# Modulated self-attention, rotary attention-FFN stack and selective-scan layer over sixteen sequences

A Trainium2 kernel in raw Bass, and a series of changes to it. Each change is traced through the code, then its result is given.

The kernel runs `setup` and then three phases over `NB` = 16 sequences of `NT` = 256 tokens, each phase as one program per engine inside an `nc.Block()`. `setup` transposes and combines weights and builds the modulation table `g.mod`. `phase_a` does one attention layer of 16 heads per trip, `phase_b` runs a software pipeline of front, attention and tail work over `ITEMS` = 96 items, and `phase_c` does the convolution, selective scan and output store. The tensor engine writes the eight PSUM banks in `ps`, the vector and scalar engines read them back to SBUF, Pool does a few SBUF steps such as `ALU.pow`, and DMAs carry inputs and outputs. Inside a phase, explicit semaphores order the engines: in the loops a producer adds a known amount per trip, and a consumer waits for a threshold computed from its trip index.

## The inputs

The reference program's inputs, by name, type and shape:

~~~text
L0_attn_hidden_states: float32 [16, 256, 128]
L0_attn_Wq: float32 [128, 128]
L0_attn_bq: float32 [128]
L0_attn_Wk: float32 [128, 128]
L0_attn_bk: float32 [128]
L0_attn_Wv: float32 [128, 128]
L0_attn_bv: float32 [128]
L0_attn_Wo: float32 [128, 128]
L0_attn_bo: float32 [128]
L0_ffn_Wqkv: float32 [6, 128, 3072]
L0_ffn_q_scale: float32 [6, 64]
L0_ffn_k_scale: float32 [6, 64]
L0_ffn_Wo: float32 [6, 1024, 128]
L0_ffn_ln_g: float32 [6, 128]
L0_ffn_ln_b: float32 [6, 128]
L0_ffn_W1: float32 [6, 128, 682]
L0_ffn_b1: float32 [6, 682]
L0_ffn_W2: float32 [6, 341, 128]
L0_ffn_b2: float32 [6, 128]
L0_c: float32 [16, 128]
L0_wmod: float32 [128, 768]
L1_attn_in_proj_w: float32 [128, 512]
L1_attn_conv_w: float32 [256, 1, 4]
L1_attn_conv_b: float32 [256]
L1_attn_x_proj_w: float32 [256, 96]
L1_attn_dt_proj_w: float32 [64, 256]
L1_attn_dt_proj_b: float32 [256]
L1_attn_A_log: float32 [256, 16]
L1_attn_D_param: float32 [256]
L1_attn_out_proj_w: float32 [256, 128]
L1_ffn_W: float32 [128, 128]
L1_ffn_b: float32 [128]
L1_ffn_lora_down: float32 [4, 100]
L1_ffn_lora_up: float32 [50, 4]
L1_ffn_down_aux: float32 [100, 128]
L1_ffn_up_aux: float32 [128, 50]
L1_c: float32 [16, 128]
L1_wmod: float32 [128, 768]
~~~

## The kernel

This version passes the check below. Parts that the changes do not touch are left out, as marked.

~~~python
from contextlib import ExitStack
import numpy as np
import concourse.bass as bass
from concourse import mybir
F32 = mybir.dt.float32
BF16 = mybir.dt.bfloat16
ALU = mybir.AluOpType
ACT = mybir.ActivationFunctionType
AX = mybir.AxisListType
P = 128
NB, NT = 16, 256
TT = NT // P
H0, D0 = 16, 8
HB, DB = 16, 64
INNER = HB * DB
WIN = 32
DEPTH = 6
FF = 341
FF_CHUNKS = [(0, 128), (128, 128), (256, FF - 256)]
NS, CH, RANK, TAPS = 16, 256, 64, 4
CC = CH // P
XD = RANK + 2 * NS
LN_EPS = 1e-5
KEYS = P + WIN
MASKED = -1e30
def wait(engine, semaphore, value):
    if isinstance(value, int) and value <= 0:
        return
    engine.wait_ge(semaphore, value)
class Store:
    def __init__(self, nc, stack, stage):
        self.nc, self.stack, self.stage = nc, stack, stage
    def sb(self, name, shape, dtype=F32):
        t = self.stack.enter_context(self.nc.sbuf_tensor(f"{self.stage}_{name}", shape, dtype))
        self.__dict__[name] = t
        return t
    def sems(self, names):
        for name in names.split():
            self.__dict__[name] = self.stack.enter_context(self.nc.semaphore(f"{self.stage}_{name}"))
def flat(ap):
    return ap.rearrange("(c p) -> p c", p=P)
def setup(nc, g, d, ps):
    with ExitStack() as stack:
# ... lines 44 to 55 left out
        @block.sync
        def _(sp):
            loads = [(g.ident[:], d.ident), (g.mask_f[:], d.mask), (s.crow[:, 0], d.L0_c), (s.crow[:, 1], d.L1_c),
                     (s.wmod[:, 0], d.L0_wmod), (s.wmod[:, 1], d.L1_wmod)]
            loads += [(s.raw_w[:, i], w) for i, w in enumerate((d.L0_attn_Wq, d.L0_attn_Wk, d.L0_attn_Wv, d.L0_attn_Wo))]
            loads += [(s.Wlin[:], d.L1_ffn_W), (s.rot[:], d.rot),
                      (s.lora_dn[:], d.L1_ffn_lora_down), (s.dn_aux[:], d.L1_ffn_down_aux),
                      (s.lora_up[:], d.L1_ffn_lora_up), (s.up_aux[:], d.L1_ffn_up_aux)]
            for dst, src in loads:
                sp.dma_start(dst, src).then_inc(s.loaded_a, 16)
            sp.wait_ge(s.loaded_a, 16 * len(loads))
        small = [(s.alog[:], d.L1_attn_A_log.rearrange("(c p) n -> p c n", p=P)),
                 (g.bv_row[:], d.L0_attn_bv.rearrange("(a n) -> a n", a=1)),
# ... lines 69 to 84 left out
        def _(act):
            act.wait_ge(s.consts, 1)
            with nc.allow_non_contiguous_dma(reason="vectors laid along partitions, once"):
                for dst, src in small:
                    act.dma_start(dst, src).then_inc(s.loaded_b, 16)
            act.wait_ge(s.loaded_a, 16 * 16)
            nc.scalar.activation(s.sig[:], s.crow[:], ACT.Exp, scale=-1.0).then_inc(s.sig_exp, 1)
            act.wait_ge(s.loaded_b, 16 * len(small))
            nc.scalar.activation(g.A[:], s.alog[:], ACT.Exp).then_inc(s.a_exp, 1)
            act.wait_ge(s.mod_done, 1)
            nc.scalar.activation(s.ga[:], g.mod[:, :, :, 2:6:3], ACT.Abs).then_inc(s.gstep, 1)
        @block.gpsimd
        def _(pool):
            nc.gpsimd.memset(g.lparam[:], 0.0)
            nc.gpsimd.memset(g.bqk[:], 0.0).then_inc(s.consts, 1)
        @block.vector
        def _(dve):
            count = [0]
            def link(ins):
                count[0] += 1
                ins.then_inc(s.chain, 1)
                dve.wait_ge(s.chain, count[0])
            nc.vector.memset(g.ones_row[:], 1.0)
            nc.vector.memset(g.neg_half[:], -0.5)
            link(nc.vector.memset(g.wqk_pad[:], 0.0))
            dve.wait_ge(s.loaded_a, 16 * 16)
            nc.vector.tensor_copy(g.ident_bf[:], g.ident[:])
            nc.vector.tensor_copy(g.mask_bf[:], g.mask_f[:])
            dve.wait_ge(s.sig_exp, 1)
            link(nc.vector.tensor_scalar_add(s.sig[:], s.sig[:], 1.0))
            link(nc.vector.reciprocal(s.sig[:], s.sig[:]))
            nc.vector.tensor_tensor(s.sig[:], s.sig[:], s.crow[:], ALU.mult).then_inc(s.sig_done, 1)
            dve.wait_ge(s.wt_full, 1)
            for i in range(2):
                nc.vector.tensor_copy(g.wqk_pad[:, i].rearrange("p (h e) -> p h e", e=32)[:, :, 0:D0],
                                      ps[:, 1, i * P:(i + 1) * P].rearrange("p (h e) -> p h e", e=D0))
            nc.vector.tensor_copy(g.wvT[:], ps[:, 1, 2 * P:3 * P])
            nc.vector.tensor_copy(g.woT[:], ps[:, 1, 3 * P:4 * P])
            nc.vector.tensor_copy(s.dnT[:], ps[0:100, 2, 0:4])
            nc.vector.tensor_copy(s.upT[:], ps[0:4, 2, 128:178])
            nc.vector.tensor_copy(s.uaT[:], ps[0:50, 2, 256:384])
            nc.vector.tensor_copy(g.wlinT[:], ps[:, 2, 384:512]).then_inc(s.wt_done, 1)
            dve.wait_ge(s.lora_full, 1)
            nc.vector.tensor_copy(s.t1[:], ps[0:4, 3, 0:P]).then_inc(s.lora_done, 1)
            dve.wait_ge(s.lora_full, 2)
            nc.vector.tensor_copy(s.t2[:], ps[0:50, 4, 0:P]).then_inc(s.lora_done, 1)
            dve.wait_ge(s.lora_full, 3)
            nc.vector.tensor_tensor(g.wlinT[:], g.wlinT[:], ps[:, 5, 0:P], ALU.add)
            dve.wait_ge(s.scT_full, 1)
            nc.vector.tensor_copy(s.scT[:], ps[:, 0, 0:2 * NB].rearrange("p (l b) -> p l b", l=2)).then_inc(s.scT_done, 1)
            dve.wait_ge(s.mod_full, 1)
            nc.vector.tensor_copy(g.mod[:], ps[:, 6, 0:12 * NB].rearrange("p (l j b) -> p l b j", l=2, j=6)).then_inc(s.mod_done, 1)
            dve.wait_ge(s.gstep, 1)
            gates = g.mod[:, :, :, 2:6:3]
            nc.vector.tensor_scalar(s.gb[:], gates, 0.0, 2.0, ALU.is_ge, ALU.mult)
            link(nc.vector.tensor_scalar_max(s.ga[:], s.ga[:], 0.25))
            link(nc.vector.tensor_scalar_add(s.gb[:], s.gb[:], -1.0))
            link(nc.vector.tensor_tensor(gates, s.ga[:], s.gb[:], ALU.mult))
            scales = g.mod[:, :, :, 1:6:3]
# ... lines 144 to 158 left out
        def _(pe):
            pe.wait_ge(s.loaded_a, 16 * 16)
            for i in range(4):
                nc.tensor.transpose(ps[:, 1, i * P:(i + 1) * P], s.raw_w[:, i], g.ident[:])
            nc.tensor.transpose(ps[0:100, 2, 0:4], s.lora_dn[:], g.ident[0:4, 0:4])
            nc.tensor.transpose(ps[0:4, 2, 128:178], s.lora_up[:], g.ident[0:50, 0:50])
            nc.tensor.transpose(ps[0:50, 2, 256:384], s.up_aux[:], g.ident[:])
            nc.tensor.transpose(ps[:, 2, 384:512], s.Wlin[:], g.ident[:]).then_inc(s.wt_full, 1)
            pe.wait_ge(s.wt_done, 1)
            nc.tensor.matmul(ps[0:4, 3, 0:P], s.dnT[:], s.dn_aux[:], start=True, stop=True).then_inc(s.lora_full, 1)
            pe.wait_ge(s.lora_done, 1)
            nc.tensor.matmul(ps[0:50, 4, 0:P], s.upT[:], s.t1[:], start=True, stop=True).then_inc(s.lora_full, 1)
            pe.wait_ge(s.lora_done, 2)
            nc.tensor.matmul(ps[:, 5, 0:P], s.t2[:], s.uaT[:], start=True, stop=True).then_inc(s.lora_full, 1)
            pe.wait_ge(s.sig_done, 1)
            for l in range(2):
                last = nc.tensor.transpose(ps[:, 0, l * NB:(l + 1) * NB], s.sig[:, l], g.ident[0:NB, 0:NB])
            last.then_inc(s.scT_full, 1)
            pe.wait_ge(s.scT_done, 1)
            for l in range(2):
                for j in range(6):
                    k = (l * 6 + j) * NB
                    last = nc.tensor.matmul(ps[:, 6, k:k + NB], s.wmod[:, l, j * P:(j + 1) * P], s.scT[:, l],
                                            start=True, stop=True)
            last.then_inc(s.mod_full, 1)
def layernorm_sb(s, pre):
    for name, shape in (("st", [P, TT, 6]), ("mv", [P, TT, 2]), ("var", [P, TT]), ("rstd", [P, TT]), ("xn", [P, TT, P])):
        s.sb(pre + name, shape)
    s.sems(" ".join(pre + x for x in ("stats", "aggr", "vready", "rready", "normed")))
def layernorm_stats(nc, dve, s, pre, src, n):
    v = s.__dict__
    st, mv, var = (v[pre + x] for x in ("st", "mv", "var"))
    for tt in range(TT):
        last = nc.vector.bn_stats(st[:, tt], src[:, tt])
    last.then_inc(v[pre + "stats"], 1)
    dve.wait_ge(v[pre + "stats"], n + 1)
    nc.vector.memset(var[:], LN_EPS)
    for tt in range(TT):
        last = nc.vector.bn_aggr(mv[:, tt], st[:, tt])
    last.then_inc(v[pre + "aggr"], 1)
    dve.wait_ge(v[pre + "aggr"], n + 1)
    nc.vector.tensor_tensor(var[:], mv[:, :, 1], var[:], ALU.add).then_inc(v[pre + "vready"], 1)
def layernorm_apply(nc, dve, s, pre, src, n):
    v = s.__dict__
    mv, rstd, xn = (v[pre + x] for x in ("mv", "rstd", "xn"))
    dve.wait_ge(v[pre + "rready"], n + 1)
    for tt in range(TT):
        last = nc.vector.tensor_scalar(xn[:, tt], src[:, tt], mv[:, tt, 0:1], rstd[:, tt:tt + 1], ALU.subtract, ALU.mult)
    last.then_inc(v[pre + "normed"], 1)
def layernorm_pool(nc, pool, s, g, pre, n):
    v = s.__dict__
    pool.wait_ge(v[pre + "vready"], n + 1)
    nc.gpsimd.tensor_tensor(v[pre + "rstd"][:], v[pre + "var"][:], g.neg_half[:, 0:TT], ALU.pow).then_inc(v[pre + "rready"], 1)
def phase_a(nc, g, d, ps):
    with ExitStack() as stack:
        s = Store(nc, stack, "a")
        s.sb("xtok", [P, TT, P]); s.sb("xTs", [P, NT]); s.sb("hT", [P, NT]); s.sb("md", [P, 6])
        s.sb("qT", [P, 4, NT]); s.sb("kT", [P, 4, NT]); s.sb("V", [P, TT, P])
        s.sb("nm", [P, H0, TT]); s.sb("ssum", [P, H0, TT]); s.sb("rinv", [P, H0, TT])
        s.sb("Pr", [P, 3, TT, NT]); s.sb("PT", [P, 2, TT, NT])
        s.sb("o", [P, TT, H0, D0]); s.sb("oT", [P, NT]); s.sb("tmp", [P, NT]); s.sb("x2s", [P, NT]); s.sb("x2tok", [P, TT, P])
        layernorm_sb(s, "l1"); layernorm_sb(s, "l2")
        s.sems("x_in md_ready hx_full xT_done hT_ready qk_full qk_ready v_full v_ready s_done max_done exp_done"
               " t_done pt_ready pv_done rinv_ready o_ready oT_full oT_ready proj_full tmp_ready x2s_ready"
               " x2_full x2tok_ready h2_full seq_done x2_kept")
        block = stack.enter_context(nc.Block())
        S_BANK, PT_BANK, QK_BANK = (1, 2, 3), (4, 5), (7, 4)
        @block.sync
        def _(sp):
            sp.dma_start(s.xtok[:], d.L0_attn_hidden_states[0].rearrange("(t p) e -> p t e", p=P)).then_inc(s.x_in, 16)
            with sp.Fori(1, NB) as n:
                sp.wait_ge(s.xT_done, n)
                sp.wait_ge(s.l1normed, n)
                sp.dma_start(s.xtok[:], d.L0_attn_hidden_states[bass.ds(n, 1)].rearrange("b (t p) e -> p (b t) e", p=P)).then_inc(s.x_in, 16)
        @block.vector
        def _(dve):
            with dve.Fori(0, NB) as n:
                dve.wait_ge(s.seq_done, n + 1)
                nc.vector.tensor_scalar_mul(s.md[:], g.mod[:, 0, bass.ds(n, 1), :].rearrange("p a k -> p (a k)"), 1.0).then_inc(s.md_ready, 1)
                dve.wait_ge(s.x_in, 16 * n + 16)
                layernorm_stats(nc, dve, s, "l1", s.xtok, n)
                layernorm_apply(nc, dve, s, "l1", s.xtok, n)
                dve.wait_ge(s.hx_full, n + 1)
                nc.vector.tensor_copy(s.xTs[:], ps[:, 0, NT:2 * NT]).then_inc(s.xT_done, 1)
                dve.wait_ge(s.v_full, n + 1)
                nc.vector.tensor_copy(s.V[:], ps[:, 5, 0:NT].rearrange("p (t e) -> p t e", t=TT)).then_inc(s.v_ready, 1)
                for h in range(H0 + 1):
                    if h < H0:
                        dve.wait_ge(s.s_done, H0 * n + h + 1)
                        nc.vector.tensor_reduce(s.nm[:, h], ps[:, S_BANK[h % 3]].rearrange("p (t k) -> p t k", t=TT),
                                                AX.X, ALU.max, negate=True).then_inc(s.max_done, 1)
                    if h >= 1:
                        k = h - 1
                        dve.wait_ge(s.t_done, H0 * n + k + 1)
                        if k >= 2:
                            dve.wait_ge(s.pv_done, H0 * n + k - 1)
                        nc.vector.tensor_copy(s.PT[:, k % 2], ps[:, PT_BANK[k % 2]].rearrange("p (t k) -> p t k", t=TT)).then_inc(s.pt_ready, 1)
                nc.vector.reciprocal(s.rinv[:], s.ssum[:]).then_inc(s.rinv_ready, 1)
                dve.wait_ge(s.rinv_ready, n + 1)
                dve.wait_ge(s.pv_done, H0 * n + H0)
                for tt in range(TT):
                    last = nc.vector.tensor_tensor(s.o[:, tt], ps[:, 6, tt * P:(tt + 1) * P].rearrange("p (h e) -> p h e", e=D0),
                                                   s.rinv[:, :, tt:tt + 1].broadcast_to((P, H0, D0)), ALU.mult)
                last.then_inc(s.o_ready, 1)
                dve.wait_ge(s.proj_full, n + 1)
                nc.vector.tensor_scalar(s.tmp[:], ps[:, 7, 0:NT], g.bo[:], s.md[:, 2:3], ALU.add, ALU.mult).then_inc(s.tmp_ready, 1)
                dve.wait_ge(s.tmp_ready, n + 1)
                nc.vector.tensor_tensor(s.x2s[:], s.tmp[:], s.xTs[:], ALU.add).then_inc(s.x2s_ready, 1)
                dve.wait_ge(s.x2_full, n + 1)
                nc.vector.tensor_copy(s.x2tok[:], ps[:, 0, 0:NT].rearrange("p (t e) -> p t e", t=TT)).then_inc(s.x2tok_ready, 1)
                dve.wait_ge(s.x2tok_ready, n + 1)
                layernorm_stats(nc, dve, s, "l2", s.x2tok, n)
                layernorm_apply(nc, dve, s, "l2", s.x2tok, n)
        @block.gpsimd
        def _(pool):
            with pool.Fori(0, NB) as n:
                layernorm_pool(nc, pool, s, g, "l1", n)
                pool.wait_ge(s.x2s_ready, n + 1)
                nc.gpsimd.tensor_copy(g.x2T[:, bass.ds(n * NT, NT)], s.x2s[:]).then_inc(s.x2_kept, 1)
                layernorm_pool(nc, pool, s, g, "l2", n)
        @block.scalar
        def _(act):
            act.sem_inc(s.seq_done, 1)
            with act.Fori(0, NB) as n:
                act.wait_ge(s.xT_done, n + 1)
                act.wait_ge(s.md_ready, n + 1)
                nc.scalar.activation(s.hT[:], ps[:, 0, 0:NT], ACT.Identity, bias=s.md[:, 0:1], scale=s.md[:, 1:2]).then_inc(s.hT_ready, 1)
                for grp in range(4):
                    act.wait_ge(s.qk_full, 4 * n + grp + 1)
                    bank = QK_BANK[grp % 2]
                    nc.scalar.activation(s.qT[:, grp], ps[:, bank, 0:NT], ACT.Identity, bias=g.bqk[:, 0, grp:grp + 1], scale=float(D0) ** -0.5)
                    nc.scalar.activation(s.kT[:, grp], ps[:, bank, NT:2 * NT], ACT.Identity, bias=g.bqk[:, 1, grp:grp + 1]).then_inc(s.qk_ready, 1)
                for h in range(H0):
                    act.wait_ge(s.max_done, H0 * n + h + 1)
                    if h >= 3:
                        act.wait_ge(s.t_done, H0 * n + h - 2)
                    for tt in range(TT):
                        last = nc.scalar.activation(s.Pr[:, h % 3, tt], ps[:, S_BANK[h % 3], tt * NT:(tt + 1) * NT], ACT.Exp,
                                                    bias=s.nm[:, h, tt:tt + 1], accum_out=s.ssum[:, h, tt:tt + 1])
                    last.then_inc(s.exp_done, 1)
                act.wait_ge(s.oT_full, n + 1)
                nc.scalar.activation(s.oT[:], ps[:, 0, 0:NT], ACT.Copy).then_inc(s.oT_ready, 1)
                act.wait_ge(s.h2_full, n + 1)
                nc.scalar.activation(g.xT[:, bass.ds(n * NT, NT)], ps[:, 0, NT:2 * NT], ACT.Identity,
                                     bias=s.md[:, 3:4], scale=s.md[:, 4:5]).then_inc(s.seq_done, 1)
        @block.tensor
        def _(pe):
            with pe.Fori(0, NB) as n:
                pe.wait_ge(s.l1normed, n + 1)
                for tt in range(TT):
                    nc.tensor.transpose(ps[:, 0, tt * P:(tt + 1) * P], s.l1xn[:, tt], g.ident[:])
                    last = nc.tensor.transpose(ps[:, 0, NT + tt * P:NT + (tt + 1) * P], s.xtok[:, tt], g.ident[:])
                last.then_inc(s.hx_full, 1)
                pe.wait_ge(s.hT_ready, n + 1)
                for grp in range(4):
# ... lines 314 to 369 left out
ITEMS = DEPTH * NB
SLOTS = HB + 3
PIECES = 6 * TT
QK_PIECES = 4 * TT
NORM_SLOT = {6: 0, 13: 1}
TRANSPOSE_SLOT = {7: 0, 8: 1, 9: 2, 10: 3, 14: 4, 16: 5, 17: 6, 18: 7}
POWER_SLOT = {3: 0, 9: 1}
OUT_SLOT = {0: 0, 1: 1, 2: 2, 3: 3}
WO_SLOT, RES_SLOT, XT_SLOT, STATS_SLOT, NORMED_SLOT, XN_SLOT = 4, 5, 6, 7, 8, 9
# ... lines 379 to 394 left out
def spare_base(n):
    only_front, both, only_tail = (len(spare_uses(*x)) for x in ((True, False), (True, True), (False, True)))
    if isinstance(n, int) and n <= 0:
        return only_front * (n + 1)
    if isinstance(n, int) and n == ITEMS:
        return 2 * only_front + both * (ITEMS - 2) + only_tail
    return 2 * only_front + both * (n - 1)
def phase_b(nc, g, d, ps):
    with ExitStack() as stack:
# ... lines 404 to 422 left out
        S_BANK, F_BANK, T_BANK, PV_BANK, SPARE = (0, 1, 2), (3, 4), 5, 6, 7
        ONE = slice(3 * P - KEYS, 3 * P)
# ... lines 425 to 435 left out
        def qk_count(j):
            return j // 6 * 4 + min(j % 6, 4)
        @block.sync
        def _(sp):
            def load_qkv(l):
                sp.dma_start(s.Wqkv[:], d.L0_ffn_Wqkv[l]).then_inc(s.wqkv_in, 16)
            def load_rest(l):
                sp.dma_start(s.Wo[:], d.L0_ffn_Wo[l].rearrange("(c p) n -> p c n", p=P)).then_inc(s.wo_in, 16)
                sp.dma_start(s.W1[:], d.L0_ffn_W1[l]).then_inc(s.w12_in, 16)
                sp.dma_start(s.W2[:, 0:2], d.L0_ffn_W2[l, 0:2 * P].rearrange("(c p) n -> p c n", p=P)).then_inc(s.w12_in, 16)
                sp.dma_start(s.W2[0:FF - 2 * P, 2], d.L0_ffn_W2[l, 2 * P:FF]).then_inc(s.w12_in, 16)
            load_qkv(0)
            load_rest(0)
            for l in range(1, DEPTH):
                sp.wait_ge(s.proj_done, PIECES * NB * l)
                load_qkv(l)
                sp.wait_ge(s.x_ready, NB * l + NB)
                load_rest(l)
            sp.wait_ge(s.wqkv_in, 16 * DEPTH)
            sp.wait_ge(s.wo_in, 16 * DEPTH)
            sp.wait_ge(s.w12_in, 48 * DEPTH)
        @block.tensor
        def _(pe):
            def body(n, odd, front, attn, tail):
# ... lines 460 to 462 left out
                def take_spare(use):
                    wait(pe, s.spare_free, spare[use])
                for slot in range(SLOTS):
# ... lines 466 to 476 left out
                    if front and slot < PIECES:
                        j, tt, c = slot, slot // 6, slot % 6
                        if j == 0:
                            pe.wait_ge(s.xs_ready, f + 1)
                            pe.wait_ge(s.wqkv_in, 16 * (f // NB) + 16)
                        wait(pe, s.act_front, PIECES * f + j - 1)
                        if j >= 2:
                            wait(pe, s.dve_uv, QK_PIECES * f + qk_count(j - 1))
                        nc.tensor.matmul(ps[:, F_BANK[j % 2]], s.xs[:, pf, tt * P:(tt + 1) * P], s.Wqkv[:, c * 512:(c + 1) * 512],
                                         start=True, stop=True).then_inc(s.proj_done, 1)
                    if attn and 2 <= slot < HB + 2:
                        k = slot - 2
# ... lines 489 to 537 left out
                    if attn and slot >= 3:
                        k = slot - 3
                        pe.wait_ge(s.pt_ready, HB * a + k + 1)
                        if k == 0:
                            pe.wait_ge(s.act_front, PIECES * a + PIECES)
                        if k % 4 == 0:
                            wait(pe, s.onorm, 4 * a + k // 4)
# ... lines 545 to 561 left out
        def _(act):
            act.wait_ge(s.zeroed, 1)
            def body(n, odd, front, attn, tail):
# ... lines 565 to 567 left out
                for slot in range(SLOTS):
                    if front and slot < PIECES:
                        j, tt, c = slot, slot // 6, slot % 6
                        act.wait_ge(s.proj_done, PIECES * f + j + 1)
                        if c < 4:
                            jq = 4 * tt + c
                            wait(act, s.dve_red, QK_PIECES * f + jq - 1)
                            nc.scalar.activation(s.sq[:, jq % 2], ps[:, F_BANK[j % 2]], ACT.Square).then_inc(s.act_front, 1)
                        else:
                            if j == 4:
                                wait(act, s.pv_done, HB * (f - 1))
                            nc.scalar.activation(s.V[:, pf, tt, (c - 4) * 512:(c - 3) * 512], ps[:, F_BANK[j % 2]],
                                                 ACT.Copy).then_inc(s.act_front, 1)
                    if attn and 2 <= slot < HB + 2:
                        k = slot - 2
# ... lines 583 to 594 left out
                    if tail:
# ... lines 596 to 600 left out
                        if slot == XN_SLOT:
                            act.wait_ge(s.spare_full, spare[("xn", 0)] + 1)
                            act.wait_ge(s.lp_ready, t + 1)
                            nc.scalar.activation(s.xnT[:], ps[:, SPARE, 0:NT], ACT.Identity, bias=s.lp[:, 1:2],
                                                 scale=s.lp[:, 0:1]).then_inc(s.spare_free, 1)
                        if slot == GELU_SLOT:
                            act.wait_ge(s.spare_free, spare[("w1", 2)] + 1)
# ... lines 608 to 618 left out
        def _(dve):
# ... lines 620 to 622 left out
            dve.wait_ge(s.zeroed, 1)
            dve.sem_inc(s.x_ready, NB)
            lower, upper = slice(0, P // 2), slice(P // 2, P)
            def body(n, odd, front, attn, tail):
                f, a, t = n + 1, n, n - 1
                pf = 1 - odd
                spare = spare_index(n, front, tail)
                if front:
                    src, lf = (f % NB) * NT, f // NB
                    if not isinstance(n, int):
                        src, lf = dve.snap(src), dve.snap(lf)
                    dve.wait_ge(s.x_ready, f + 1)
                    wait(dve, s.proj_done, PIECES * (f - 1))
                    nc.vector.tensor_scalar_mul(s.xs[lower, pf], g.xT[lower, bass.ds(src, NT)], 1.0)
                    nc.vector.tensor_scalar_mul(s.xs[upper, pf, 1:NT], g.xT[upper, bass.ds(src, NT - 1)], 1.0).then_inc(s.xs_ready, 1)
                if tail:
                    dst, lt = (t % NB) * NT, t // NB
                    if not isinstance(n, int):
                        dst, lt = dve.snap(dst), dve.snap(lt)
                    x_lower, x_upper, x_all = g.xT[lower, bass.ds(dst, NT)], g.xT[upper, bass.ds(dst, NT - 1)], g.xT[:, bass.ds(dst, NT)]
                    nc.vector.tensor_scalar_mul(s.lp[:], g.lparam[:, bass.ds(lt, 1), :].rearrange("p a k -> p (a k)"), 1.0).then_inc(s.lp_ready, 1)
                for slot in range(SLOTS):
                    if attn and slot < HB:
                        h = slot
                        dve.wait_ge(s.s_done, HB * a + h + 1)
                        nc.vector.tensor_reduce(s.nm[:, h], ps[:, S_BANK[h % 3], 0:TT * KEYS].rearrange("p (t k) -> p t k", t=TT),
                                                AX.X, ALU.max, negate=True).then_inc(s.max_done, 1)
                    if front and slot < PIECES and slot % 6 < 4:
                        j, tt, c = slot, slot // 6, slot % 6
                        jq, which = 4 * tt + c, c // 2
                        dve.wait_ge(s.act_front, PIECES * f + j + 1)
                        if j == 0:
                            wait(dve, s.spare_full, spare_base(n))
                        wait(dve, s.pool_add, QK_PIECES * f + jq - 1)
                        raw = ps[:, F_BANK[j % 2]].rearrange("p (h z e) -> p h z e", z=2, e=DB // 2)
                        turned = s.vt[:, jq % 2].rearrange("p (h z e) -> p h z e", z=2, e=DB // 2)
                        sin = g.rotab[:, bass.ds(lf, 1), 2 * which + 1, tt]
                        nc.vector.tensor_tensor(s.w[:, tt, c * 512:(c + 1) * 512].rearrange("p (h e) -> p h e", e=DB),
                                                ps[:, F_BANK[j % 2]].rearrange("p (h e) -> p h e", e=DB),
                                                g.rotab[:, bass.ds(lf, 1), 2 * which, tt].broadcast_to((P, 8, DB)), ALU.mult)
                        for z in range(2):
                            last = nc.vector.tensor_tensor(turned[:, :, z], raw[:, :, 1 - z],
                                                           sin[:, :, z * (DB // 2):(z + 1) * (DB // 2)].broadcast_to((P, 8, DB // 2)), ALU.mult)
                        last.then_inc(s.dve_uv, 1)
                        nc.vector.tensor_reduce(s.ss[:, tt, c * 8:(c + 1) * 8], s.sq[:, jq % 2].rearrange("p (h e) -> p h e", e=DB),
                                                AX.X, ALU.add).then_inc(s.dve_red, 1)
                        if c == 3:
                            dve.wait_ge(s.dve_red, QK_PIECES * f + 4 * tt + 4)
                            nc.vector.tensor_scalar_max(s.ssm[:, tt], s.ss[:, tt], 1e-24).then_inc(s.clamp_done, 1)
                    if tail:
                        if slot == RES_SLOT:
                            dve.wait_ge(s.spare_full, spare[("wo", 0)] + 1)
                            nc.vector.tensor_tensor(x_all, ps[:, SPARE, 0:NT], x_all, ALU.add).then_inc(s.spare_free, 1)
                            dve.wait_ge(s.spare_free, spare[("wo", 0)] + 1)
                            nc.vector.tensor_scalar_mul(s.xs2[lower], x_lower, 1.0)
                            nc.vector.tensor_scalar_mul(s.xs2[upper, 1:NT], x_upper, 1.0).then_inc(s.shifted, 1)
                        if slot == STATS_SLOT:
                            dve.wait_ge(s.spare_full, spare[("xt", 0)] + 1)
                            nc.vector.tensor_copy(s.xtok[:], ps[:, SPARE, 0:NT].rearrange("p (t e) -> p t e", t=TT)).then_inc(s.spare_free, 1)
                            dve.wait_ge(s.spare_free, spare[("xt", 0)] + 1)
                            layernorm_stats(nc, dve, s, "ff", s.xtok, t)
                        if slot == NORMED_SLOT:
                            layernorm_apply(nc, dve, s, "ff", s.xtok, t)
                        if slot in W1_SLOT:
# ... lines 687 to 689 left out
                            nc.vector.tensor_scalar_add(s.hgate[0:width, c], ps[0:width, SPARE, NT:2 * NT], s.lp[0:width, 6 + c:7 + c])
                            nc.vector.tensor_scalar_add(s.ha[0:width, c], ps[0:width, SPARE, 0:NT], s.lp[0:width, 3 + c:4 + c]).then_inc(s.spare_free, 1)
                        if slot == END_SLOT:
                            dve.wait_ge(s.spare_full, spare[("w2", 0)] + 1)
                            nc.vector.scalar_tensor_tensor(out=x_all, in0=ps[:, SPARE, 0:NT], scalar=s.lp[:, 2:3], in1=x_all,
                                                           op0=ALU.add, op1=ALU.add).then_inc(s.spare_free, 1)
                            dve.wait_ge(s.spare_free, spare[("w2", 0)] + 1)
                            dve.sem_inc(s.x_ready, 1)
# ... lines 698 to 719 left out
        def _(pool):
            def body(n, odd, front, attn, tail):
                f, t = n + 1, n - 1
                for slot in range(SLOTS):
                    if front and slot < PIECES and slot % 6 < 4:
                        tt, c = slot // 6, slot % 6
                        jq = 4 * tt + c
                        pool.wait_ge(s.dve_uv, QK_PIECES * f + jq + 1)
                        rows = s.w[:, tt, c * 512:(c + 1) * 512]
                        nc.gpsimd.tensor_tensor(rows, rows, s.vt[:, jq % 2], ALU.add).then_inc(s.pool_add, 1)
                    if front and slot in POWER_SLOT:
                        tt = POWER_SLOT[slot]
                        pool.wait_ge(s.clamp_done, TT * f + tt + 1)
                        nc.gpsimd.tensor_tensor(s.rn[:, tt], s.ssm[:, tt], g.neg_half[:], ALU.pow).then_inc(s.pool_r, 1)
                    if tail and slot == STATS_SLOT:
                        layernorm_pool(nc, pool, s, g, "ff", t)
                    if tail and slot == GELU_SLOT:
                        pool.wait_ge(s.gelu_done, t + 1)
                        nc.gpsimd.tensor_tensor(s.hg[:], s.ha[:], s.gl[:], ALU.mult).then_inc(s.hg_ready, 1)
            program(pool, body)
def phase_c(nc, g, d, ps, out):
    with ExitStack() as stack:
# ... lines 742 to 751 left out
        s.sems("w_in zeroed md_ready x3_ready x3_full x3tok_ready h_full hT_ready in_full res_ready xp_ready conv_step h_ready xd_full xd_ready"
               " dl_full zb_ready abs_done exp_done sp_done delta_ready du_ready dA_ready b_full bu_ready scan_done c_full yc_ready y_full"
               " y1_ready y_ready op_full x4_ready x4_full x4tok_ready h2_full hT2_ready lin_full tmp_ready x5_ready out_full xout_ready stored")
        block = stack.enter_context(nc.Block())
        PAIRS = NS // 2
        B_BANK, C_BANK, Y_BANK = (4, 5), (6, 7), 2
        @block.sync
        def _(sp):
            for dst, src in ((s.Win[:], d.L1_attn_in_proj_w), (s.Wx[:], d.L1_attn_x_proj_w.rearrange("(c p) n -> p c n", p=P)),
                             (s.Wdt[:], d.L1_attn_dt_proj_w), (s.Wout[:], d.L1_attn_out_proj_w.rearrange("(c p) n -> p c n", p=P)),
                             (s.sel[:], d.sel)):
                sp.dma_start(dst, src).then_inc(s.w_in, 16)
            with sp.Fori(0, NB) as n:
                sp.wait_ge(s.xout_ready, n + 2)
                sp.dma_start(out[bass.ds(n, 1)].rearrange("b (t p) e -> p (b t) e", p=P), s.xout[:]).then_inc(s.stored, 16)
            sp.wait_ge(s.stored, 16 * NB + 16)
        @block.vector
        def _(dve):
            nc.vector.memset(s.dA[:], 0.0)
            nc.vector.memset(s.xp[:], 0.0).then_inc(s.zeroed, 1)
            dve.wait_ge(s.zeroed, 1)
            with dve.Fori(0, NB) as n:
                at = dve.snap(n * NT)
                dve.wait_ge(s.xout_ready, n + 1)
                nc.vector.tensor_scalar_mul(s.md0[:], g.mod[:, 0, bass.ds(n, 1), :].rearrange("p a k -> p (a k)"), 1.0)
                nc.vector.tensor_scalar_mul(s.md[:], g.mod[:, 1, bass.ds(n, 1), :].rearrange("p a k -> p (a k)"), 1.0).then_inc(s.md_ready, 1)
                dve.wait_ge(s.md_ready, n + 1)
                nc.vector.scalar_tensor_tensor(out=s.x3T[:], in0=g.xT[:, bass.ds(at, NT)], scalar=s.md0[:, 5:6], in1=g.x2T[:, bass.ds(at, NT)],
                                               op0=ALU.mult, op1=ALU.add).then_inc(s.x3_ready, 1)
                dve.wait_ge(s.x3_full, n + 1)
                nc.vector.tensor_copy(s.x3tok[:], ps[:, 0, 0:NT].rearrange("p (t e) -> p t e", t=TT)).then_inc(s.x3tok_ready, 1)
                dve.wait_ge(s.x3tok_ready, n + 1)
                layernorm_stats(nc, dve, s, "l1", s.x3tok, n)
# ... lines 785 to 803 left out
                dve.wait_ge(s.sp_done, n + 1)
                nc.vector.scalar_tensor_tensor(out=s.delta[:], in0=s.zb[:], scalar=0.0, in1=s.za[:], op0=ALU.max, op1=ALU.add).then_inc(s.delta_ready, 1)
                dve.wait_ge(s.delta_ready, n + 1)
                nc.vector.tensor_tensor(s.du[:], s.delta[:], s.h[:], ALU.mult).then_inc(s.du_ready, 1)
# ... lines 808 to 837 left out
                nc.vector.scalar_tensor_tensor(out=s.x4T[:], in0=ps[:, 0, 0:NT], scalar=s.md[:, 2:3], in1=s.x3T[:],
                                               op0=ALU.mult, op1=ALU.add).then_inc(s.x4_ready, 1)
                dve.wait_ge(s.x4_full, n + 1)
                nc.vector.tensor_copy(s.x4tok[:], ps[:, 1, 0:NT].rearrange("p (t e) -> p t e", t=TT)).then_inc(s.x4tok_ready, 1)
# ... lines 842 to 844 left out
                dve.wait_ge(s.lin_full, n + 1)
                nc.vector.tensor_scalar(s.tmp[:], ps[:, 0, 0:NT], g.blin[:], s.md[:, 5:6], ALU.add, ALU.mult).then_inc(s.tmp_ready, 1)
                dve.wait_ge(s.tmp_ready, n + 1)
                nc.vector.tensor_tensor(s.x5T[:], s.tmp[:], s.x4T[:], ALU.add).then_inc(s.x5_ready, 1)
        @block.gpsimd
        def _(pool):
            with pool.Fori(0, NB) as n:
                layernorm_pool(nc, pool, s, g, "l1", n)
                layernorm_pool(nc, pool, s, g, "l2", n)
        @block.scalar
        def _(act):
            act.wait_ge(s.zeroed, 1)
            act.sem_inc(s.xout_ready, 1)
            act.sem_inc(s.stored, 16)
            with act.Fori(0, NB) as n:
                act.wait_ge(s.h_full, n + 1)
                act.wait_ge(s.md_ready, n + 1)
                nc.scalar.activation(s.hT[:], ps[:, 0, NT:2 * NT], ACT.Identity, bias=s.md[:, 0:1], scale=s.md[:, 1:2]).then_inc(s.hT_ready, 1)
                act.wait_ge(s.in_full, n + 1)
                nc.scalar.activation(s.sr[:], ps[:, 3].rearrange("p (c t) -> p c t", c=CC), ACT.Silu).then_inc(s.res_ready, 1)
                act.wait_ge(s.conv_step, TAPS * n + TAPS)
                nc.scalar.activation(s.h[:], s.cv[:], ACT.Silu).then_inc(s.h_ready, 1)
                act.wait_ge(s.zb_ready, n + 1)
                nc.scalar.activation(s.za[:], s.zb[:], ACT.Abs).then_inc(s.abs_done, 1)
                act.wait_ge(s.abs_done, n + 1)
                nc.scalar.activation(s.za[:], s.za[:], ACT.Exp, scale=-1.0).then_inc(s.exp_done, 1)
                act.wait_ge(s.exp_done, n + 1)
                nc.scalar.activation(s.za[:], s.za[:], ACT.Ln, bias=1.0).then_inc(s.sp_done, 1)
                act.wait_ge(s.delta_ready, n + 1)
                for c in range(CC):
                    for i in range(NS):
                        last = nc.scalar.activation(s.dA[:, c, i, 1:NT], s.delta[:, c, 1:NT], ACT.Exp, scale=g.A[:, c, i:i + 1])
                    last.then_inc(s.dA_ready, 1)
                act.wait_ge(s.h2_full, n + 1)
                nc.scalar.activation(s.hT2[:], ps[:, 1, NT:2 * NT], ACT.Identity, bias=s.md[:, 3:4], scale=s.md[:, 4:5]).then_inc(s.hT2_ready, 1)
                act.wait_ge(s.out_full, n + 1)
                act.wait_ge(s.stored, 16 * n + 16)
                nc.scalar.activation(s.xout[:], ps[:, 0, NT:2 * NT].rearrange("p (t e) -> p t e", t=TT), ACT.Copy).then_inc(s.xout_ready, 1)
        @block.tensor
        def _(pe):
            pe.wait_ge(s.w_in, 16 * 5)
            with pe.Fori(0, NB) as n:
                pe.wait_ge(s.x3_ready, n + 1)
                for tt in range(TT):
                    last = nc.tensor.transpose(ps[:, 0, tt * P:(tt + 1) * P], s.x3T[:, tt * P:(tt + 1) * P], g.ident[:])
                last.then_inc(s.x3_full, 1)
                pe.wait_ge(s.l1normed, n + 1)
                for tt in range(TT):
                    last = nc.tensor.transpose(ps[:, 0, NT + tt * P:NT + (tt + 1) * P], s.l1xn[:, tt], g.ident[:])
                last.then_inc(s.h_full, 1)
                pe.wait_ge(s.hT_ready, n + 1)
                for c in range(2 * CC):
                    bank = 1 if c < CC else 3
                    last = nc.tensor.matmul(ps[:, bank, c % CC * NT:(c % CC + 1) * NT], s.Win[:, c * P:(c + 1) * P], s.hT[:], start=True, stop=True)
                last.then_inc(s.in_full, 1)
                pe.wait_ge(s.h_ready, n + 1)
                for c in range(CC):
                    last = nc.tensor.matmul(ps[0:XD, 2, 0:NT], s.Wx[:, c], s.h[:, c], start=c == 0, stop=c == CC - 1)
                last.then_inc(s.xd_full, 1)
                pe.wait_ge(s.xd_ready, n + 1)
                pe.wait_ge(s.res_ready, n + 1)
                for c in range(CC):
                    last = nc.tensor.matmul(ps[:, 3, c * NT:(c + 1) * NT], s.Wdt[:, c * P:(c + 1) * P], s.xd[0:RANK], start=True, stop=True)
                last.then_inc(s.dl_full, 1)
                for which, banks, used, full in ((0, B_BANK, s.bu_ready, s.b_full), (1, C_BANK, s.yc_ready, s.c_full)):
                    for i in range(PAIRS):
                        if i >= 2:
                            pe.wait_ge(used, PAIRS * n + i - 1)
                        for k in range(2):
                            last = nc.tensor.matmul(ps[:, banks[i % 2], k * NT:(k + 1) * NT], s.sel[:, which * NS + 2 * i + k], s.xd[:], start=True, stop=True)
                        last.then_inc(full, 1)
                for i in range(NS):
                    pe.wait_ge(s.yc_ready, PAIRS * n + i // 2 + 1)
                    last = nc.tensor.matmul(ps[:, Y_BANK], g.ident[:], s.bu[:, :, i], start=i == 0, stop=i == NS - 1)
                last.then_inc(s.y_full, 1)
                pe.wait_ge(s.y_ready, n + 1)
                for c in range(CC):
                    last = nc.tensor.matmul(ps[:, 0, 0:NT], s.Wout[:, c], s.y[:, c], start=c == 0, stop=c == CC - 1)
                last.then_inc(s.op_full, 1)
                pe.wait_ge(s.x4_ready, n + 1)
                for tt in range(TT):
                    last = nc.tensor.transpose(ps[:, 1, tt * P:(tt + 1) * P], s.x4T[:, tt * P:(tt + 1) * P], g.ident[:])
                last.then_inc(s.x4_full, 1)
                pe.wait_ge(s.l2normed, n + 1)
                for tt in range(TT):
                    last = nc.tensor.transpose(ps[:, 1, NT + tt * P:NT + (tt + 1) * P], s.l2xn[:, tt], g.ident[:])
                last.then_inc(s.h2_full, 1)
                pe.wait_ge(s.hT2_ready, n + 1)
                nc.tensor.matmul(ps[:, 0, 0:NT], g.wlinT[:], s.hT2[:], start=True, stop=True).then_inc(s.lin_full, 1)
                pe.wait_ge(s.x5_ready, n + 1)
                for tt in range(TT):
                    last = nc.tensor.transpose(ps[:, 0, NT + tt * P:NT + (tt + 1) * P], s.x5T[:, tt * P:(tt + 1) * P], g.ident[:])
                last.then_inc(s.out_full, 1)
INPUTS = ["L0_attn_hidden_states", "L0_attn_Wq", "L0_attn_bq", "L0_attn_Wk", "L0_attn_bk", "L0_attn_Wv", "L0_attn_bv",
# ... lines 939 to 945 left out
def build(nc, d, out):
    with ExitStack() as stack:
# ... lines 948 to 957 left out
        ps = stack.enter_context(nc.psum_tensor("ps", [P, 8, 512], F32))
# ... lines 959 to 983 left out
def kernel(**inputs):
# ... lines 985 to 990 left out
    for name, a in given.items():
        arrays["in_" + name] = a
        d.__dict__[name] = nc.dram_tensor("in_" + name, a.shape, mybir.dt.from_np(a.dtype), kind="ExternalInput").ap()
    out = nc.dram_tensor("out", (NB, NT, P), F32, kind="ExternalOutput").ap()
# ... lines 995 to 998 left out
~~~

## The check

Each version is built for the chip and then run in the instruction-level simulator with its race detector on. The run must end, and the outputs must be finite and agree with the reference within bounds. A version can fail by a data race (a PSUM bank conflict among them), a semaphore race, a deadlock, NaN or inf, wrong values, a read of memory that it has not written, or a refusal by the build. The simulator fills memory that was never written with NaN and refuses most reads of bytes that still belong to an earlier tile.

## Change 1, to the kernel above

~~~diff
--- before.py
+++ after.py
@@ -233,7 +233,7 @@
         @block.vector
         def _(dve):
             with dve.Fori(0, NB) as n:
-                dve.wait_ge(s.seq_done, n + 1)
+                dve.wait_ge(s.seq_done, n)
                 nc.vector.tensor_scalar_mul(s.md[:], g.mod[:, 0, bass.ds(n, 1), :].rearrange("p a k -> p (a k)"), 1.0).then_inc(s.md_ready, 1)
                 dve.wait_ge(s.x_in, 16 * n + 16)
                 layernorm_stats(nc, dve, s, "l1", s.xtok, n)
@@ -278,7 +278,6 @@
                 layernorm_pool(nc, pool, s, g, "l2", n)
         @block.scalar
         def _(act):
-            act.sem_inc(s.seq_done, 1)
             with act.Fori(0, NB) as n:
                 act.wait_ge(s.xT_done, n + 1)
                 act.wait_ge(s.md_ready, n + 1)
@@ -762,9 +761,9 @@
                              (s.sel[:], d.sel)):
                 sp.dma_start(dst, src).then_inc(s.w_in, 16)
             with sp.Fori(0, NB) as n:
-                sp.wait_ge(s.xout_ready, n + 2)
+                sp.wait_ge(s.xout_ready, n + 1)
                 sp.dma_start(out[bass.ds(n, 1)].rearrange("b (t p) e -> p (b t) e", p=P), s.xout[:]).then_inc(s.stored, 16)
-            sp.wait_ge(s.stored, 16 * NB + 16)
+            sp.wait_ge(s.stored, 16 * NB)
         @block.vector
         def _(dve):
             nc.vector.memset(s.dA[:], 0.0)
@@ -772,7 +771,7 @@
             dve.wait_ge(s.zeroed, 1)
             with dve.Fori(0, NB) as n:
                 at = dve.snap(n * NT)
-                dve.wait_ge(s.xout_ready, n + 1)
+                dve.wait_ge(s.xout_ready, n)
                 nc.vector.tensor_scalar_mul(s.md0[:], g.mod[:, 0, bass.ds(n, 1), :].rearrange("p a k -> p (a k)"), 1.0)
                 nc.vector.tensor_scalar_mul(s.md[:], g.mod[:, 1, bass.ds(n, 1), :].rearrange("p a k -> p (a k)"), 1.0).then_inc(s.md_ready, 1)
                 dve.wait_ge(s.md_ready, n + 1)
@@ -854,8 +853,6 @@
         @block.scalar
         def _(act):
             act.wait_ge(s.zeroed, 1)
-            act.sem_inc(s.xout_ready, 1)
-            act.sem_inc(s.stored, 16)
             with act.Fori(0, NB) as n:
                 act.wait_ge(s.h_full, n + 1)
                 act.wait_ge(s.md_ready, n + 1)
@@ -878,7 +875,7 @@
                 act.wait_ge(s.h2_full, n + 1)
                 nc.scalar.activation(s.hT2[:], ps[:, 1, NT:2 * NT], ACT.Identity, bias=s.md[:, 3:4], scale=s.md[:, 4:5]).then_inc(s.hT2_ready, 1)
                 act.wait_ge(s.out_full, n + 1)
-                act.wait_ge(s.stored, 16 * n + 16)
+                act.wait_ge(s.stored, 16 * n)
                 nc.scalar.activation(s.xout[:], ps[:, 0, NT:2 * NT].rearrange("p (t e) -> p t e", t=TT), ACT.Copy).then_inc(s.xout_ready, 1)
         @block.tensor
         def _(pe):
~~~

The change removes the scalar engine's initial increments of `s.seq_done`, `s.xout_ready` and `s.stored`, and lowers the shown waits on them by the same amount. Two things are to be checked: whether every wait on these three semaphores matches a count starting at zero, and whether `s.md`, `s.md0` and `s.xout` are still rewritten only after the previous sequence's readers finish.

All three counts now begin at zero. In `phase_a` the last activation of each trip raises `s.seq_done` by 1, and the vector engine asks for `n`: 0 first, then one per finished sequence. In `phase_c` the activation filling `s.xout` raises `s.xout_ready` by 1; the vector engine asks for `n` and the store of sequence `n` for `n + 1`. Each store adds 16 to `s.stored`; the scalar engine asks for `16 * n`, and the closing `16 * NB` = 256 is exactly 16 stores.

`phase_a` reads `s.md` in two activations, the second of which raises `s.seq_done`, and in the vector step awaited through `s.tmp_ready`. The Trainium skill's PSUM page states that the scalar queue is strict FIFO, so a count of `n` covers them all. In `phase_c` the `s.hT` and `s.hT2` activations precede the `s.xout` one in that queue. The vector reads of `s.md0` and `s.md` feed `s.x3_ready`, `s.x4_ready` and `s.x5_ready`, which the tensor engine awaits before `s.out_full`. `s.xout` is rewritten on trip `n` after `n` complete stores.

Verdict: it passes the check.

Result: the version passed the check.

## Change 2, on top of change 1

~~~diff
--- before.py
+++ after.py
@@ -192,12 +192,11 @@
         last = nc.vector.bn_stats(st[:, tt], src[:, tt])
     last.then_inc(v[pre + "stats"], 1)
     dve.wait_ge(v[pre + "stats"], n + 1)
-    nc.vector.memset(var[:], LN_EPS)
     for tt in range(TT):
         last = nc.vector.bn_aggr(mv[:, tt], st[:, tt])
     last.then_inc(v[pre + "aggr"], 1)
     dve.wait_ge(v[pre + "aggr"], n + 1)
-    nc.vector.tensor_tensor(var[:], mv[:, :, 1], var[:], ALU.add).then_inc(v[pre + "vready"], 1)
+    nc.vector.tensor_scalar_add(var[:], mv[:, :, 1], LN_EPS).then_inc(v[pre + "vready"], 1)
 def layernorm_apply(nc, dve, s, pre, src, n):
     v = s.__dict__
     mv, rstd, xn = (v[pre + x] for x in ("mv", "rstd", "xn"))
@@ -225,8 +224,7 @@
         S_BANK, PT_BANK, QK_BANK = (1, 2, 3), (4, 5), (7, 4)
         @block.sync
         def _(sp):
-            sp.dma_start(s.xtok[:], d.L0_attn_hidden_states[0].rearrange("(t p) e -> p t e", p=P)).then_inc(s.x_in, 16)
-            with sp.Fori(1, NB) as n:
+            with sp.Fori(0, NB) as n:
                 sp.wait_ge(s.xT_done, n)
                 sp.wait_ge(s.l1normed, n)
                 sp.dma_start(s.xtok[:], d.L0_attn_hidden_states[bass.ds(n, 1)].rearrange("b (t p) e -> p (b t) e", p=P)).then_inc(s.x_in, 16)
~~~

The change replaces the `LN_EPS` memset and `tensor_tensor` add in `layernorm_stats` with one `tensor_scalar_add`, and folds the first `s.xtok` load into the sync loop. Two things are to be checked: whether `var` is written only after `bn_aggr` has filled `mv` and the Pool engine has read the previous `var`, and whether the loop's waits admit the load at `n` = 0.

`mv` is filled by two `bn_aggr` instructions, the second raising `aggr`, and `dve.wait_ge(v[pre + "aggr"], n + 1)` still stands ahead of the new `tensor_scalar_add`. That instruction reads `mv[:, :, 1]` and writes `var`, both [128, 2], so the sum is again variance plus `LN_EPS`, and it carries the one `vready` increment Pool waits for.

Pool's `ALU.pow` reads `var` and raises `rready`; `layernorm_apply` waits for `rready` at `n + 1`. In `phase_a` the apply follows its stats directly on the vector engine, and in `phase_b` it sits in slot 8 after slot 7. In `phase_c` `s.xout_ready` at `n` depends on the tensor engine having passed `s.l1normed` and `s.l2normed` at `n`, which only `layernorm_apply` raises. The next write of `var` therefore follows Pool's read everywhere.

In the sync loop, trip 0 has both thresholds at 0 and loads sequence 0. Trip `n` needs `s.xT_done` and `s.l1normed` at `n`, after the transposes and the apply of sequence `n - 1`. Sixteen loads of 16 counts match `16 * n + 16`.

Verdict: it passes the check.

Result: the version passed the check.

## Change 3, on top of change 1

~~~diff
--- before.py
+++ after.py
@@ -225,8 +225,7 @@
         S_BANK, PT_BANK, QK_BANK = (1, 2, 3), (4, 5), (7, 4)
         @block.sync
         def _(sp):
-            sp.dma_start(s.xtok[:], d.L0_attn_hidden_states[0].rearrange("(t p) e -> p t e", p=P)).then_inc(s.x_in, 16)
-            with sp.Fori(1, NB) as n:
+            with sp.Fori(0, NB) as n:
                 sp.wait_ge(s.xT_done, n)
                 sp.wait_ge(s.l1normed, n)
                 sp.dma_start(s.xtok[:], d.L0_attn_hidden_states[bass.ds(n, 1)].rearrange("b (t p) e -> p (b t) e", p=P)).then_inc(s.x_in, 16)
@@ -853,6 +852,8 @@
         @block.scalar
         def _(act):
             act.wait_ge(s.zeroed, 1)
+            act.sem_inc(s.xout_ready, 1)
+            act.sem_inc(s.stored, 16)
             with act.Fori(0, NB) as n:
                 act.wait_ge(s.h_full, n + 1)
                 act.wait_ge(s.md_ready, n + 1)
~~~

The change folds the first `s.xtok` load into the sync loop and adds initial scalar-engine increments of `s.xout_ready` and `s.stored` in `phase_c`. Two things are to be checked: whether the load at `n` = 0 can issue before `s.xT_done` and `s.l1normed` are incremented, and whether the thresholds on `s.xout_ready` and `s.stored` order each write of `s.xout` against its store.

In the sync loop of `phase_a`, trip 0 asks `s.xT_done` and `s.l1normed` for 0, which zero counts satisfy, so sequence 0 loads. Trip `n` asks both for `n`, which come after the transposes and the apply on sequence `n - 1`. This place holds.

In `phase_c` the version it starts from counts from zero: the store of sequence `n` waits for `sp.wait_ge(s.xout_ready, n + 1)`. Now `act.sem_inc(s.xout_ready, 1)` runs as soon as `s.zeroed` is raised by the second memset. The count is 1 with no sequence computed, so the store on trip 0 passes its threshold of 1 and reads `s.xout`. The first write of `s.xout` is the scalar activation behind `s.out_full` at 1, the end of a whole sequence. The store reads bytes that `phase_c` has not yet written; a chip would send stale data to `out`.

Other thresholds slip too: `16 * n` on `s.stored` is met one store early, and the vector engine's `n` on `s.xout_ready` one sequence early. Both matter only from trip 1.

Verdict: it reads memory that it has not written, or goes out of bounds.

Result: the version read memory that it had not written, or went out of bounds.

~~~text
RuntimeError: Attempt to read data for sbuf tensor c_xout (id: 137) accessed memory that's potentially conflicting with
  - b_o (line 34, 
~~~

## Change 4, on top of change 2

~~~diff
--- before.py
+++ after.py
@@ -114,6 +114,8 @@
             link(nc.vector.tensor_scalar_add(s.sig[:], s.sig[:], 1.0))
             link(nc.vector.reciprocal(s.sig[:], s.sig[:]))
             nc.vector.tensor_tensor(s.sig[:], s.sig[:], s.crow[:], ALU.mult).then_inc(s.sig_done, 1)
+            dve.wait_ge(s.scT_full, 1)
+            nc.vector.tensor_copy(s.scT[:], ps[:, 0, 0:2 * NB].rearrange("p (l b) -> p l b", l=2)).then_inc(s.scT_done, 1)
             dve.wait_ge(s.wt_full, 1)
             for i in range(2):
                 nc.vector.tensor_copy(g.wqk_pad[:, i].rearrange("p (h e) -> p h e", e=32)[:, :, 0:D0],
@@ -130,8 +132,6 @@
             nc.vector.tensor_copy(s.t2[:], ps[0:50, 4, 0:P]).then_inc(s.lora_done, 1)
             dve.wait_ge(s.lora_full, 3)
             nc.vector.tensor_tensor(g.wlinT[:], g.wlinT[:], ps[:, 5, 0:P], ALU.add)
-            dve.wait_ge(s.scT_full, 1)
-            nc.vector.tensor_copy(s.scT[:], ps[:, 0, 0:2 * NB].rearrange("p (l b) -> p l b", l=2)).then_inc(s.scT_done, 1)
             dve.wait_ge(s.mod_full, 1)
             nc.vector.tensor_copy(g.mod[:], ps[:, 6, 0:12 * NB].rearrange("p (l j b) -> p l b j", l=2, j=6)).then_inc(s.mod_done, 1)
             dve.wait_ge(s.gstep, 1)
@@ -192,11 +192,12 @@
         last = nc.vector.bn_stats(st[:, tt], src[:, tt])
     last.then_inc(v[pre + "stats"], 1)
     dve.wait_ge(v[pre + "stats"], n + 1)
+    nc.vector.memset(var[:], LN_EPS)
     for tt in range(TT):
         last = nc.vector.bn_aggr(mv[:, tt], st[:, tt])
     last.then_inc(v[pre + "aggr"], 1)
     dve.wait_ge(v[pre + "aggr"], n + 1)
-    nc.vector.tensor_scalar_add(var[:], mv[:, :, 1], LN_EPS).then_inc(v[pre + "vready"], 1)
+    nc.vector.tensor_tensor(var[:], mv[:, :, 1], var[:], ALU.add).then_inc(v[pre + "vready"], 1)
 def layernorm_apply(nc, dve, s, pre, src, n):
     v = s.__dict__
     mv, rstd, xn = (v[pre + x] for x in ("mv", "rstd", "xn"))
@@ -277,7 +278,7 @@
         @block.scalar
         def _(act):
             with act.Fori(0, NB) as n:
-                act.wait_ge(s.xT_done, n + 1)
+                act.wait_ge(s.hx_full, n + 1)
                 act.wait_ge(s.md_ready, n + 1)
                 nc.scalar.activation(s.hT[:], ps[:, 0, 0:NT], ACT.Identity, bias=s.md[:, 0:1], scale=s.md[:, 1:2]).then_inc(s.hT_ready, 1)
                 for grp in range(4):
@@ -647,7 +648,7 @@
                     if front and slot < PIECES and slot % 6 < 4:
                         j, tt, c = slot, slot // 6, slot % 6
                         jq, which = 4 * tt + c, c // 2
-                        dve.wait_ge(s.act_front, PIECES * f + j + 1)
+                        dve.wait_ge(s.proj_done, PIECES * f + j + 1)
                         if j == 0:
                             wait(dve, s.spare_full, spare_base(n))
                         wait(dve, s.pool_add, QK_PIECES * f + jq - 1)
@@ -661,6 +662,7 @@
                             last = nc.vector.tensor_tensor(turned[:, :, z], raw[:, :, 1 - z],
                                                            sin[:, :, z * (DB // 2):(z + 1) * (DB // 2)].broadcast_to((P, 8, DB // 2)), ALU.mult)
                         last.then_inc(s.dve_uv, 1)
+                        dve.wait_ge(s.act_front, PIECES * f + j + 1)
                         nc.vector.tensor_reduce(s.ss[:, tt, c * 8:(c + 1) * 8], s.sq[:, jq % 2].rearrange("p (h e) -> p h e", e=DB),
                                                 AX.X, ALU.add).then_inc(s.dve_red, 1)
                         if c == 3:
~~~

The change moves the `s.scT` copy earlier in `setup`, restores the `LN_EPS` memset, and relaxes two waits to `s.hx_full` and `s.proj_done`. Two things are to be checked: whether the tensor engine can raise `s.scT_full` without vector increments issued after the moved copy, and whether `ps` bank 0 and `F_BANK` are overwritten only after both scalar and vector reads finish.

In `setup` the vector engine now raises `s.sig_done`, then stops at `dve.wait_ge(s.scT_full, 1)`. `s.scT_full` is raised by the `s.sig` transposes on the tensor engine. Ahead of them in that program stand `pe.wait_ge(s.wt_done, 1)` and two waits on `s.lora_done`. `s.wt_done` is raised by the vector copy into `g.wlinT`, and `s.lora_done` by the copies into `s.t1` and `s.t2`, all now behind the stopped wait.

The circle closes: the tensor engine raises `s.wt_full` and stops with `s.wt_done` at 0; the vector engine holds that increment behind `s.scT_full`, also 0. The scalar engine, waiting for `s.mod_done` at 1, stops too, because the copy into `g.mod` is never reached.

For `F_BANK`, piece `j` needs `s.act_front` at `PIECES * f + j - 1` and, from `j` = 2, `s.dve_uv`, so the reads of the earlier piece precede the overwrite. For bank 0, `s.hx_full` admits scalar and vector reads together, as `s.proj_done` does for `F_BANK`. The Trainium skill's PSUM page calls such same-bank reads a collision on the chip, but `setup` stops first.

Verdict: it deadlocks.

Result: the version deadlocked.

~~~text
DeadlockException: Deadlock detected!
simulate(): machine quiescent with 53 timeline(s) still parked — deadlock:
  core 0 I-104: parked on SemWait { wait: SyncWait { sync_type: semaphore, id: 108, ant_name: Some("setup_mod_done"), wait_mode: sem_ge_imm, wait_value: Some(1), wait_reg: None }, receive_overhead_ns: 8 }
  core 0 I-125: parked on SemWait { wait: SyncWait { sync_type: semaphore, id: 105, ant_name: Some("setup_scT_full"), wait_mode: sem_ge_imm, wait_value: Some(1), wait_reg: None }, receive_overhead_ns: 7 }
  core 0 I-127: parked on DeviceAcquire { device: Engine { engine: DVE, component: WAIT_STAGE }, role: OTHER, parts: DeviceParts { mask: 65535, mode: 0 } }
  core 0 I-128: parked on DeviceAcquire { device: Engine { engine: DVE, component: WAIT_STAGE }, role: OTHER, parts: DeviceParts { mask: 65535, mode: 0 } }
[cut]
~~~

## Change 5, on top of change 1

~~~diff
--- before.py
+++ after.py
@@ -225,8 +225,7 @@
         S_BANK, PT_BANK, QK_BANK = (1, 2, 3), (4, 5), (7, 4)
         @block.sync
         def _(sp):
-            sp.dma_start(s.xtok[:], d.L0_attn_hidden_states[0].rearrange("(t p) e -> p t e", p=P)).then_inc(s.x_in, 16)
-            with sp.Fori(1, NB) as n:
+            with sp.Fori(0, NB) as n:
                 sp.wait_ge(s.xT_done, n)
                 sp.wait_ge(s.l1normed, n)
                 sp.dma_start(s.xtok[:], d.L0_attn_hidden_states[bass.ds(n, 1)].rearrange("b (t p) e -> p (b t) e", p=P)).then_inc(s.x_in, 16)
@@ -632,14 +631,14 @@
                         src, lf = dve.snap(src), dve.snap(lf)
                     dve.wait_ge(s.x_ready, f + 1)
                     wait(dve, s.proj_done, PIECES * (f - 1))
-                    nc.vector.tensor_scalar_mul(s.xs[lower, pf], g.xT[lower, bass.ds(src, NT)], 1.0)
-                    nc.vector.tensor_scalar_mul(s.xs[upper, pf, 1:NT], g.xT[upper, bass.ds(src, NT - 1)], 1.0).then_inc(s.xs_ready, 1)
+                    nc.vector.tensor_copy(s.xs[lower, pf], g.xT[lower, bass.ds(src, NT)])
+                    nc.vector.tensor_copy(s.xs[upper, pf, 1:NT], g.xT[upper, bass.ds(src, NT - 1)]).then_inc(s.xs_ready, 1)
                 if tail:
                     dst, lt = (t % NB) * NT, t // NB
                     if not isinstance(n, int):
                         dst, lt = dve.snap(dst), dve.snap(lt)
                     x_lower, x_upper, x_all = g.xT[lower, bass.ds(dst, NT)], g.xT[upper, bass.ds(dst, NT - 1)], g.xT[:, bass.ds(dst, NT)]
-                    nc.vector.tensor_scalar_mul(s.lp[:], g.lparam[:, bass.ds(lt, 1), :].rearrange("p a k -> p (a k)"), 1.0).then_inc(s.lp_ready, 1)
+                    nc.vector.tensor_copy(s.lp[:], g.lparam[:, bass.ds(lt, 1), :].rearrange("p a k -> p (a k)")).then_inc(s.lp_ready, 1)
                 for slot in range(SLOTS):
                     if attn and slot < HB:
                         h = slot
~~~

The change folds the first `s.xtok` load into the sync loop and replaces three multiplications by 1.0 in `phase_b` with `tensor_copy`. Two things are to be checked: whether the loop's waits admit the load at `n` = 0 and protect `s.xtok` afterwards, and whether each `tensor_copy` accepts its operands and leaves the same values in `s.xs` and `s.lp`.

On trip 0 of the sync loop both thresholds are 0 and both semaphores start at 0, so the load of sequence 0 issues. On trip `n`, `s.l1normed` at `n` follows the statistics and apply of sequence `n - 1`. `s.xT_done` at `n` follows `s.hx_full`, raised by the last transpose of `s.xtok`. Every reader is covered, and 16 loads give the counts that `16 * n + 16` asks for.

The two `s.xs` copies keep their operands: partitions 0 to 63 by 256 columns, and 64 to 127 by 255 columns, SBUF to SBUF, with source and destination starting on the same partition. The third copies one row group of `g.lparam` into `s.lp` through an unchanged rearrange. The Trainium skill's VectorE page gives fp32 internal compute, so a product with 1.0 is the element itself, and any conversion takes place at the same write.

`s.xs_ready` and `s.lp_ready` remain attached to the same positions. The waits ahead of `s.xs` stay: `PIECES * (f - 1)` covers the front that last used slot `pf`.

Verdict: it passes the check.

Result: the version passed the check.

## Change 6, on top of change 2

~~~diff
--- before.py
+++ after.py
@@ -192,11 +192,12 @@
         last = nc.vector.bn_stats(st[:, tt], src[:, tt])
     last.then_inc(v[pre + "stats"], 1)
     dve.wait_ge(v[pre + "stats"], n + 1)
+    nc.vector.memset(var[:], LN_EPS)
     for tt in range(TT):
         last = nc.vector.bn_aggr(mv[:, tt], st[:, tt])
     last.then_inc(v[pre + "aggr"], 1)
     dve.wait_ge(v[pre + "aggr"], n + 1)
-    nc.vector.tensor_scalar_add(var[:], mv[:, :, 1], LN_EPS).then_inc(v[pre + "vready"], 1)
+    nc.vector.tensor_tensor(var[:], mv[:, :, 1], var[:], ALU.add).then_inc(v[pre + "vready"], 1)
 def layernorm_apply(nc, dve, s, pre, src, n):
     v = s.__dict__
     mv, rstd, xn = (v[pre + x] for x in ("mv", "rstd", "xn"))
~~~

The change makes `layernorm_stats` fill `var` with `LN_EPS` by a memset and add the variance with `tensor_tensor`, in place of one `tensor_scalar_add`. Two things are to be checked: whether the memset of `var` has completed when `tensor_tensor` reads it after the wait on the `aggr` semaphore, and whether the Pool engine has finished reading the previous `var` before the memset in every phase.

The memset of `var` is issued after the wait on `stats` and before two `bn_aggr` instructions, which write `mv` only. The second raises `aggr`, and the vector engine waits for it at `n + 1` before `tensor_tensor` reads `var`. The Trainium skill's VectorE page says that the pipe drain alone does not make a same-engine read after a write safe, and that a semaphore or one intervening operation removes the stale read. Here two operations and a semaphore wait stand between. The in-place add yields variance plus `LN_EPS` and raises `vready` once.

Pool's `ALU.pow` reads `var` and raises `rready`, and `layernorm_apply` waits for `rready` at `n + 1`. In `phase_a` each apply directly follows its stats on the vector engine, ahead of the next trip's memset. In `phase_b` the apply sits in `NORMED_SLOT` = 8, after `STATS_SLOT` = 7 and before the next item's slot 7.

In `phase_c` the vector engine begins trip `n` with `s.xout_ready` at `n`. That count follows `s.out_full`, before which the tensor engine passed `s.l1normed` and `s.l2normed` at `n`, raised only by `layernorm_apply`. Pool's reads come first in all three.

Verdict: it passes the check.

Result: the version passed the check.
